# A change to a kernel

A Trainium2 kernel in raw Bass. Each change is traced through the code before it is run; then its result is given, and at the end why.

## The kernel

This version passes the check below. Parts that the changes do not touch are left out, as marked.

~~~python
from contextlib import ExitStack
import numpy as np
import concourse.bass as bass
from concourse import mybir
F32 = mybir.dt.float32
F32R = mybir.dt.float32r
U32 = mybir.dt.uint32
ALU = mybir.AluOpType
ACT = mybir.ActivationFunctionType
AX = mybir.AxisListType
P = 128
NB, L, D = 4, 512, 128
NT = L // P
NS = 64
NC = 3
TAPS = 4
NH = 2
HA, DH, G, J = 16, 8, 4, 4
S = 77
E, FC = 8, 2
U = E * FC
EPS = 1e-5
UNDERFLOW = -110.0
LOG_TERMS = 8
SCALE = float(DH) ** -0.5
CW, CB, ALOG, DTB, DSK, BQ, BK, BV = 0, 12, 15, 17, 19, 21, 25, 29
NSMALL = 30
IDENT, TRI, LAST, ONES, MQ, MK, KEEP, IND, SELC, IOTA = 0, 128, 256, 384, 512, 513, 514, 515, 531, 539
NCST = 547
WZ, WX, WDT = 0, 256, 640
# ... lines 31 to 48 left out
def decoder_kernel(nc, x_feat, x_tok, ctx_feat, small, cst, bo_row, w_in, w_out, wq, wk, wv, wo,
                   router, w1, v1, w2, out):
    with ExitStack() as ctx:
        def sb(name, shape, dt=F32):
            return ctx.enter_context(nc.sbuf_tensor(name, shape, dt))
        def sem(name):
            return ctx.enter_context(nc.semaphore(name))
# ... lines 56 to 75 left out
        ones = con[:, ONES:ONES + P]
        cwh = sb("cwh", [P, NC * TAPS + NC])
        sel = sb("sel", [P, HA + E], F32R)
        aexp = sb("aexp", [P, NH])
        dtx = sb("dtx", [P, 5, NB * NT * NH])
        dta = sb("dta", [P, NB * NT * NH])
        sc = sb("sc", [P, NB, 4, NT * NH])
        kc = sb("kc", [P, NB, G, S], F32R)
        vc = sb("vc", [S, NB, D])
        half = sb("half", [P, NT])
        kst = sb("kst", [P, HA, S], F32R)
        vst = sb("vst", [P, HA, 32])
        scb = sb("scb", [P, 4, NT * NH])
        xt = sb("xt", [P, NT, D])
        raw = sb("raw", [P, NC, TAPS - 1 + L])
        acc = sb("acc", [P, NC, L])
        xs = sb("xs", [P, NC, L])
        gz = sb("gz", [P, NH, L])
        dd = sb("dd", [P, NH, L])
        bw = sb("bw", [P, NH, NT - 1, NS])
        st = sb("st", [NS, NH, NT - 1, D])
# ... lines 97 to 131 left out
        gm = x2c = rsum
        q32 = dd
        x1bo = res[0]
        def xtok(h, c):
            return raw[:, h, TAPS - 1 + c * P:TAPS - 1 + (c + 1) * P]
        F = [ctx.enter_context(nc.psum_tensor(f"front{i}", [P, 512], F32)) for i in range(4)]
        M = [ctx.enter_context(nc.psum_tensor(f"moe{i}", [P, 512], F32)) for i in range(3)]
        Y = ctx.enter_context(nc.psum_tensor("moe_y", [P, 512], F32))
        ld_x, ld_tok, ld_late, ld_ctx, ld_w, ld_c, ld_moe = (sem(n) for n in (
            "ld_x", "ld_tok", "ld_late", "ld_ctx", "ld_w", "ld_c", "ld_moe"))
        c_low, stored = sem("c_low"), sem("stored")
        su = {n: sem(f"su_{n}") for n in (
            "high", "low", "taps", "dt_p", "dt_x", "dt_neg", "dt_exp", "log1p", "dt", "dta", "aexp",
            "cs_p", "cs", "end_p", "end_d", "end_exp", "end_w", "total", "key_p", "key32", "keyH",
            "keyS", "key_in", "val_p", "val_in", "zero", "sel", "moeH", "moeL", "half")}
        counts = dict(
            proj=5, csb=2, xtT=2, btT=1, gdot=1, upd=2, ydot=2, wout_d=1, x1T=1, qdot=4, tsc=16,
            mT=1, ksc=HA, pv=4, wo_d=1, x2T=1, logit=1, ab=2 * U, w2d=U,
            raw_c=3, tap0=3, tanh_c=3, tanh_z=2, ecs_r=2, dec=2, xtok_r=2, x1h=1, q32_r=4, mt_r=1,
            prob=HA, attb_r=1, x2h=1, x2c_r=1, lexp=1, tanh_m=U, ye_r=E,
            conv=9, xs_r=3, gz_r=2, dd_r=8, bw_r=6, gm_r=1, m_r=8, s_r=6, y1_r=2,
            res0=1, res1=1, stat0=4, stat1=4, stat2=4, mv0=4, mv1=4, mv2=4,
            norm0=4, norm1=4, norm2=4, x1l=1, qh_r=4, qst_r=4, tmax=16, msplit=3,
            att_r=1, rs_r=1, x2l=1, lgv=10, topv=16, moe_u=U, moe_h=U,
            scb_r=1, copies=8, csd_r=2, yg_r=2, bo_r=1, eps0=1, eps1=1, eps2=1, rstd0=1, rstd1=1, rstd2=1,
            yadd=E,
        )
        done = {n: sem(n) for n in counts}
        def reach(eng, name, b, k, alone=False):
            if k <= 0:
                return
            v = counts[name] * b + k
            if not isinstance(v, int):
                if alone:
                    v = eng.to_reg(v)
                    eng.wait_ge(ld_c, 32)
                eng.wait_ge(done[name], v)
            elif v > 0:
                eng.wait_ge(done[name], v)
        def row(b):
            return bass.ds(b * L, L)
        block = ctx.enter_context(nc.Block())
        LAST_TAP = (2, 0, 1)
        AT_CONV, AT_SCAN, AT_GATE, AT_NORM1, AT_QUERY, AT_MAX, AT_SCORE, AT_SUM = (
            range(0, 2), range(2, 4), range(4, 5), range(5, 7), range(7, 8), range(8, 10), range(10, 14),
            range(14, 16))
        @block.sync
        def _(sp):
            sp.dma_start(win, w_in).then_inc(ld_w, 16)
            sp.dma_start(con[:, :], cst).then_inc(ld_c, 16)
            sp.dma_start(sm[:, :], small).then_inc(ld_c, 16)
            sp.dma_start(xf[:, :], x_feat).then_inc(ld_x, 16)
            sp.dma_start(cx, ctx_feat).then_inc(ld_ctx, 16)
            sp.dma_start(wqk[:, 1, :], wk).then_inc(ld_ctx, 16)
            sp.dma_start(wqk[:, 0, :], wq).then_inc(ld_ctx, 16)
            sp.dma_start(wvs[:, :], wv).then_inc(ld_ctx, 16)
            sp.dma_start(wout[:, :, :], w_out).then_inc(ld_late, 16)
            sp.dma_start(bo[:, :], bo_row).then_inc(ld_late, 16)
            sp.dma_start(wos[:, :], wo).then_inc(ld_late, 16)
            sp.dma_start(wr[:, :], router).then_inc(ld_late, 16)
            sp.dma_start(w1s[:, 0, :], w1).then_inc(ld_moe, 16)
            sp.dma_start(w1s[:, 1, :], v1).then_inc(ld_moe, 16)
            sp.dma_start(w2s[:, :, :], w2).then_inc(ld_moe, 16)
            def load_tokens(b):
                reach(sp, "res0", b - 1, 1)
                sp.dma_start(xt[:, :, :], x_tok[:, b, :, :]).then_inc(ld_tok, 16)
            def lower_c(b):
                reach(sp, "csd_r", b - 1, 2)
                reach(sp, "gdot", b - 1, 1)
                reach(sp, "xs_r", b, 1)
                sp.dma_start(clow[:, :], xs[NS:P, 2, :]).then_inc(c_low, 16)
            def store(b):
                reach(sp, "norm2", b, 4)
                sp.dma_start(out[:, b, :, :], res[2][:, :, :]).then_inc(stored, 16)
            load_tokens(0)
            lower_c(0)
            with sp.Fori(1, NB) as b:
                load_tokens(b)
                lower_c(b)
                store(b - 1)
                total = sp.to_reg(16 * b)
                sp.wait_ge(ld_c, 32)
                sp.wait_ge(stored, total)
            store(NB - 1)
            sp.wait_ge(stored, 16 * NB)
        @block.tensor
        def _(pe):
            def split3(o, wH, wL, xH, xL, signal):
                pe.matmul(o, wH, xH, start=True, stop=False)
                pe.matmul(o, wH, xL, start=False, stop=False)
                pe.matmul(o, wL, xH, start=False, stop=True).then_inc(signal, 1)
            def setup():
                pe.wait_ge(ld_x, 16)
                pe.wait_ge(ld_w, 16)
                for t in range(NB * NT):
                    mm = pe.matmul(F[0][:, NH * t:NH * t + NH], xf[:, t * P:(t + 1) * P],
                                   win[:, WDT:WDT + NH], start=True, stop=True)
                mm.then_inc(su["dt_p"], 1)
                pe.wait_ge(ld_c, 32)
                pe.wait_ge(su["dta"], 2)
                pe.matmul(F[1][:, 0:NB * NT * NH], tri, dta[:, :], start=True, stop=True).then_inc(su["cs_p"], 1)
                pe.wait_ge(su["cs"], 1)
                pe.matmul(F[2][:, 0:NB * NT * NH].rearrange("p (b c) -> p b c", b=NB), last,
                          sc[:, :, 0, :], start=True, stop=True).then_inc(su["end_p"], 1)
                pe.wait_ge(su["high"], 6)
                pe.wait_ge(su["low"], 6)
                pe.wait_ge(su["end_d"], 1)
                pe.wait_ge(su["total"], 1)
                for g in range(G):
                    split3(F[g][:, 0:NB * S], wkH[:, g * P:(g + 1) * P], wkL[:, g * P:(g + 1) * P],
                           cxH, cxL, su["key_p"])
                for b in range(NB):
                    mm = pe.matmul(M[0][0:S, b * D:(b + 1) * D], cx[:, b * S:(b + 1) * S], wvs[:, :],
                                   start=True, stop=True)
                mm.then_inc(su["val_p"], 1)
# ... lines 247 to 274 left out
            def experts_end(m):
                down(m, U - 2)
                down(m, U - 1)
            def units(m, which):
                if m is not None:
                    for u in which:
                        unit(m, u)
# ... lines 282 to 286 left out
            def front(b, m):
                def project(bank, col):
                    split3(F[bank][:, :], winH[:, col:col + P], winL[:, col:col + P],
                           xfH[:, row(b)], xfL[:, row(b)], done["proj"])
# ... lines 291 to 293 left out
                for h in range(NH):
                    reach(pe, "tap0", b, 1 + h)
                    for c in range(NT):
                        col = scb[:, 0, NH * c + h:NH * c + h + 1]
                        mm = pe.matmul(F[1 + h][:, c * P:(c + 1) * P], col.to_broadcast([P, P]), ident,
                                       start=True, stop=True)
                    mm.then_inc(done["csb"], 1)
                if m is not None:
                    columns(m)
# ... lines 303 to 308 left out
                for h in range(NH):
                    reach(pe, "xs_r", b, h + 2)
                    reach(pe, "gz_r", b, h + 1)
                    for c in range(NT):
                        mm = pe.transpose(F[(3, 0)[h]][:, c * P:(c + 1) * P], xs[:, h, c * P:(c + 1) * P], ident)
                    mm.then_inc(done["xtT"], 1)
                reach(pe, "dd_r", b, 4, alone=True)
                reach(pe, "ecs_r", b, 1, alone=True)
                for c in range(NT - 1):
                    mm = pe.transpose(F[1][:, c * NS:(c + 1) * NS], xs[0:NS, 2, c * P:(c + 1) * P], ident[0:NS, 0:NS])
                mm.then_inc(done["btT"], 1)
                pe.wait_ge(c_low, 16 * (b + 1))
                reach(pe, "dd_r", b, 8)
                reach(pe, "ecs_r", b, 2)
                for c in range(NT):
                    mm = pe.matmul(F[2][:, c * P:(c + 1) * P], xs[0:NS, 2, c * P:(c + 1) * P],
                                   clow[:, c * P:(c + 1) * P], start=True, stop=True)
                mm.then_inc(done["gdot"], 1)
                units(m, AT_SCAN)
                reach(pe, "bw_r", b, 6)
                reach(pe, "xtok_r", b, 2)
                for h in range(NH):
                    for c in range(NT - 1):
                        mm = pe.matmul(F[(1, 3)[h]][0:NS, c * P:(c + 1) * P], bw[:, h, c, :],
                                       xtok(h, c), start=True, stop=True)
                    mm.then_inc(done["upd"], 1)
                for h in range(NH):
                    reach(pe, "m_r", b, 4 * h + 4)
                    reach(pe, "csd_r", b, h + 1)
                    for c in range(NT):
                        o = F[(0, 2)[h]][:, c * P:(c + 1) * P]
                        mm = pe.matmul(o, xtok(h, c), dd[:, h, c * P:(c + 1) * P],
                                       start=True, stop=(c == 0))
                        if c:
                            reach(pe, "s_r", b, NH * c if c < NT - 1 else 6)
# ... lines 344 to 347 left out
                reach(pe, "yg_r", b, 2)
                for t in range(NT):
                    for h in range(NH):
                        mm = pe.matmul(F[1][:, t * D:(t + 1) * D], y1[:, h, t * P:(t + 1) * P],
                                       wout[:, h, :], start=(h == 0), stop=(h == NH - 1))
                mm.then_inc(done["wout_d"], 1)
                units(m, AT_NORM1)
                reach(pe, "norm0", b, 4)
                for t in range(NT):
                    mm = pe.transpose(F[3][:, t * P:(t + 1) * P], x1[:, t, :], ident)
                mm.then_inc(done["x1T"], 1)
                reach(pe, "x1h", b, 1)
                reach(pe, "x1l", b, 1)
                for g in range(G):
# ... lines 362 to 365 left out
                for i in range(NT * G):
# ... lines 367 to 373 left out
                    pe.matmul(F[g][:, 0:J * S], qst[:, g, t * P:(t + 1) * P],
                              kst[:, J * g:J * g + J, :].rearrange("p j s -> p (j s)"),
                              start=True, stop=True).then_inc(done["tsc"], 1)
                reach(pe, "msplit", b, 3)
                for t in range(NT):
# ... lines 379 to 382 left out
                def scores(h):
                    i = h % 2
                    reach(pe, "prob", b, h - 1)
                    pe.matmul(F[i][0:S, :], kst[:, h, :], qst[:, h // J, :], start=True, stop=False)
                    pe.matmul(F[i][0:S, :], sel[:, h:h + 1].to_broadcast([P, S]), mt[:, :],
                              start=False, stop=True).then_inc(done["ksc"], 1)
                def values(g):
                    reach(pe, "prob", b, J * g + J)
                    if g == 0:
                        reach(pe, "copies", b, 8)
                    for o, w in ((F[2], lambda h: vst[:, h, :]), (F[3], lambda h: ones[:, 32 * g:32 * g + 32])):
                        for j in range(J):
                            mm = pe.matmul(o[32 * j:32 * j + 32, :], w(J * g + j), pr[:, g % 2, j, :],
                                           start=(g == 0), stop=(g == G - 1))
                    mm.then_inc(done["pv"], 1)
                for h in range(HA):
                    scores(h)
                    g, j = divmod(h, J)
                    if j == 1:
                        units(m, AT_SCORE[g:g + 1])
                        if g:
                            values(g - 1)
                values(G - 1)
                units(m, AT_SUM)
                if m is not None:
                    experts_end(m)
                reach(pe, "attb_r", b, 1)
                for t in range(NT):
                    mm = pe.matmul(F[0][:, t * D:(t + 1) * D], att[:, t * P:(t + 1) * P], wos[:, :],
                                   start=True, stop=True)
                mm.then_inc(done["wo_d"], 1)
            setup()
            pe.wait_ge(su["key32"], G)
            pe.wait_ge(ld_late, 64)
            pe.wait_ge(su["zero"], 5)
# ... lines 418 to 431 left out
        def _(act):
            def setup():
                act.wait_ge(ld_w, 16)
                act.activation(winH[:, WZ:WX], win[:, WZ:WX], ACT.Copy, scale=0.5).then_inc(su["high"], 1)
                act.activation(winH[:, WX:WDT], win[:, WX:WDT], ACT.Copy).then_inc(su["high"], 1)
                act.wait_ge(ld_x, 16)
                act.activation(xfH[:, :], xf[:, :], ACT.Copy).then_inc(su["high"], 1)
                act.wait_ge(ld_c, 32)
                act.activation(aexp[:, :], sm[:, ALOG:ALOG + NH], ACT.Exp).then_inc(su["aexp"], 1)
                act.wait_ge(su["dt_neg"], 1)
                act.activation(dtx[:, 1, :], dtx[:, 1, :], ACT.Exp).then_inc(su["dt_exp"], 1)
                act.wait_ge(su["end_d"], 1)
                act.activation(sc[:, :, 2, :], sc[:, :, 2, :], ACT.Exp).then_inc(su["end_exp"], 1)
                act.wait_ge(su["end_p"], 1)
                act.activation(sc[:, :, 3, :], F[2][:, 0:NB * NT * NH].rearrange("p (b c) -> p b c", b=NB),
                               ACT.Exp).then_inc(su["total"], 1)
                act.wait_ge(ld_ctx, 64)
                act.activation(cxH, cx, ACT.Copy).then_inc(su["high"], 1)
                act.activation(wkH, wqk[:, 1, :], ACT.Copy).then_inc(su["high"], 1)
                act.activation(wqH[:, :], wqk[:, 0, :], ACT.Copy).then_inc(su["high"], 1)
                for g in range(G):
                    act.wait_ge(su["key_p"], g + 1)
                    if g:
                        act.wait_ge(su["keyS"], g)
                    act.activation(k32, F[g][:, 0:NB * S], ACT.Identity,
                                   bias=sm[:, BK + g:BK + g + 1]).then_inc(su["key32"], 1)
                act.wait_ge(su["taps"], 1)
            def setup_experts():
                act.wait_ge(ld_moe, 48)
                act.activation(w1H[:, 0, :], w1s[:, 0, :], ACT.Copy, scale=0.5).then_inc(su["moeH"], 1)
                act.activation(w1H[:, 1, :], w1s[:, 1, :], ACT.Copy).then_inc(su["moeH"], 1)
            def expert_out(m, e):
# ... lines 464 to 476 left out
            def units(m, which):
                if m is not None:
                    for u in which:
                        unit(m, u)
            def experts_end(m):
                expert_out(m, E - 2)
                expert_out(m, E - 1)
            def columns(m):
                reach(act, "x2T", m, 1)
                act.activation(x2H[:, :], F[0][:, :], ACT.Copy).then_inc(done["x2h"], 1)
                act.copy(x2c[:, :], F[0][:, :]).then_inc(done["x2c_r"], 1)
            def router(m):
                reach(act, "lgv", m, 2)
                act.activation(lg[:, 1, :, :], lg[:, 0, :, :], ACT.Exp).then_inc(done["lexp"], 1)
            def front(b, m):
                for i in range(NC):
                    reach(act, "proj", b, i + 1)
                    reach(act, "conv", b - 1, 9)
                    act.activation(raw[:, i, TAPS - 1:], F[1 + i][:, :], ACT.Copy).then_inc(done["raw_c"], 1)
                    reach(act, "xs_r", b - 1, 3)
                    act.activation(acc[:, i, :], F[1 + i][:, :], ACT.Identity,
                                   bias=cwh[:, NC * TAPS + i:NC * TAPS + i + 1],
                                   scale=cwh[:, TAPS * i + 3:TAPS * i + 4]).then_inc(done["tap0"], 1)
                for h in range(NH):
                    reach(act, "csb", b, h + 1)
                    reach(act, "csd_r", b - 1, 2)
                    act.activation(ecs[:, h, :], F[1 + h][0:NS, :], ACT.Exp).then_inc(done["ecs_r"], 1)
                if m is not None:
                    columns(m)
                for h in range(NH):
                    reach(act, "proj", b, 4 + h)
                    reach(act, "gz_r", b - 1, 2)
                    act.activation(gz[:, h, :], F[(3, 0)[h]][:, :], ACT.Tanh).then_inc(done["tanh_z"], 1)
                units(m, AT_CONV[0:1])
                if m is not None:
                    router(m)
                for k, i in enumerate(LAST_TAP):
                    reach(act, "conv", b, 7 + k)
                    act.activation(xs[:, i, :], acc[:, i, :], ACT.Tanh).then_inc(done["tanh_c"], 1)
                units(m, AT_CONV[1:])
                for h in range(NH):
                    reach(act, "dd_r", b, 4 * h + 4)
                    act.activation(dd[:, h, :], dd[:, h, :], ACT.Exp).then_inc(done["dec"], 1)
                for h in range(NH):
                    reach(act, "xtT", b, h + 1)
                    act.copy(raw[:, h, TAPS - 1:], F[(3, 0)[h]][:, :]).then_inc(done["xtok_r"], 1)
                units(m, AT_SCAN)
                units(m, AT_GATE)
                units(m, AT_NORM1)
                reach(act, "x1T", b, 1)
                act.activation(x1H[:, :], F[3][:, :], ACT.Copy).then_inc(done["x1h"], 1)
                for g in range(G):
                    reach(act, "qdot", b, g + 1)
                    reach(act, "qst_r", b, g - 1)
                    act.activation(q32[:, g % 2, :], F[g][:, :], ACT.Identity,
                                   bias=sm[:, BQ + g:BQ + g + 1]).then_inc(done["q32_r"], 1)
                units(m, AT_QUERY)
                units(m, AT_MAX)
                reach(act, "mT", b, 1)
                act.activation(mt[0:2 * HA, :], F[0][0:2 * HA, :], ACT.Copy).then_inc(done["mt_r"], 1)
                for h in range(HA):
                    g, j = divmod(h, J)
                    reach(act, "ksc", b, h + 1)
                    if g >= 2 and j == 0:
                        reach(act, "pv", b, g - 1)
                    act.activation(pr[0:S, g % 2, j, :], F[h % 2][0:S, :], ACT.Exp, scale=SCALE).then_inc(done["prob"], 1)
                    if j == 1:
                        units(m, AT_SCORE[g:g + 1])
                units(m, AT_SUM)
                if m is not None:
                    experts_end(m)
                reach(act, "att_r", b, 1)
                act.activation(att[:, :], att[:, :], ACT.Identity, bias=sm[:, BV:BV + 1]).then_inc(done["attb_r"], 1)
            setup()
            setup_experts()
# ... lines 552 to 560 left out
        def _(dve):
            def f32(ap):
                return ap.bitcast(F32)
            def over(ap, n):
                return ap.unsqueeze(1).broadcast_to([ap.shape[0], n, ap.shape[1]])
# ... lines 566 to 582 left out
            def setup():
                dve.wait_ge(ld_c, 32)
                dve.tensor_scalar(cwh[:, :], sm[:, CW:CW + NC * TAPS + NC], 0.5, None, ALU.mult).then_inc(su["taps"], 1)
                dve.wait_ge(su["high"], 2)
                dve.scalar_tensor_tensor(winL[:, WZ:WX], win[:, WZ:WX], 0.5, f32(winH[:, WZ:WX]),
                                         ALU.mult, ALU.subtract).then_inc(su["low"], 1)
                dve.tensor_tensor(winL[:, WX:WDT], win[:, WX:WDT], f32(winH[:, WX:WDT]), ALU.subtract).then_inc(su["low"], 1)
                dve.wait_ge(su["dt_p"], 1)
                dve.tensor_tensor(dtx[:, 0, :].rearrange("p (t h) -> p t h", h=NH),
                                  F[0][:, 0:NB * NT * NH].rearrange("p (t h) -> p t h", h=NH),
                                  over(sm[:, DTB:DTB + NH], NB * NT), ALU.add).then_inc(su["dt_x"], 1)
                dve.wait_ge(su["dt_x"], 1)
                dve.scalar_tensor_tensor(dtx[:, 1, :], dtx[:, 0, :], -1.0, dtx[:, 0, :], ALU.mult, ALU.min).then_inc(su["dt_neg"], 1)
                dve.wait_ge(su["high"], 3)
                dve.tensor_tensor(xfL[:, :], xf[:, :], f32(xfH[:, :]), ALU.subtract).then_inc(su["low"], 1)
                log1p()
                dve.scalar_tensor_tensor(sc[:, :, 1, :], dtx[:, 0, :].rearrange("p (b c) -> p b c", b=NB), 0.0,
                                         dtx[:, 1, :].rearrange("p (b c) -> p b c", b=NB),
                                         ALU.max, ALU.add).then_inc(su["dt"], 1)
                dve.wait_ge(su["dt"], 1)
                dve.wait_ge(su["aexp"], 1)
                for b in range(NB):
                    i = dve.scalar_tensor_tensor(
                        dta[:, b * NT * NH:(b + 1) * NT * NH].rearrange("p (t h) -> p t h", h=NH),
                        sc[:, b, 1, :].rearrange("p (t h) -> p t h", h=NH), -1.0, over(aexp[:, :], NT),
                        ALU.mult, ALU.mult)
                i.then_inc(su["dta"], 1)
                dve.wait_ge(su["dta"], 1)
                dve.tensor_scalar(dta[:, :], dta[:, :], UNDERFLOW, None, ALU.max).then_inc(su["dta"], 1)
                dve.wait_ge(su["cs_p"], 1)
                dve.tensor_copy(sc[:, :, 0, :], F[1][:, 0:NB * NT * NH].rearrange("p (b c) -> p b c", b=NB)).then_inc(su["cs"], 1)
                dve.wait_ge(su["cs"], 1)
                dve.wait_ge(su["end_p"], 1)
                dve.tensor_tensor(sc[:, :, 2, :], F[2][:, 0:NB * NT * NH].rearrange("p (b c) -> p b c", b=NB),
                                  sc[:, :, 0, :], ALU.subtract).then_inc(su["end_d"], 1)
                dve.wait_ge(su["end_exp"], 1)
                dve.tensor_tensor(sc[:, :, 2, :], sc[:, :, 2, :], sc[:, :, 1, :], ALU.mult).then_inc(su["end_w"], 1)
                dve.wait_ge(su["high"], 6)
                dve.tensor_tensor(cxL, cx, f32(cxH), ALU.subtract).then_inc(su["low"], 1)
                dve.tensor_tensor(wkL, wqk[:, 1, :], f32(wkH), ALU.subtract).then_inc(su["low"], 1)
                dve.tensor_tensor(wqL[:, :], wqk[:, 0, :], f32(wqH[:, :]), ALU.subtract).then_inc(su["low"], 1)
                for g in range(G):
                    dve.wait_ge(su["key32"], g + 1)
                    if g:
                        dve.wait_ge(su["key_in"], g)
                    dve.tensor_copy(kH, k32).then_inc(su["keyH"], 1)
                    dve.wait_ge(su["keyH"], g + 1)
                    dve.scalar_tensor_tensor(kst0, f32(kH), con[:, MK:MK + 1], k32,
                                             ALU.mult, ALU.add).then_inc(su["keyS"], 1)
                    dve.wait_ge(su["keyS"], g + 1)
                    dve.tensor_scalar(kc[:, :, g, :], kst0.rearrange("p (b s) -> p b s", b=NB),
                                      con[:, KEEP:KEEP + 1], None, ALU.mult).then_inc(su["key_in"], 1)
                dve.wait_ge(su["val_p"], 1)
                dve.tensor_copy(vc[:, :, :], M[0][0:S, :].rearrange("p (b d) -> p b d", b=NB)).then_inc(su["val_in"], 1)
# ... lines 637 to 645 left out
            def units(m, which):
                if m is not None:
                    for u in which:
                        unit(m, u)
            def statistics(k, b):
                if k == 2:
                    reach(dve, "yadd", b, E)
                else:
                    reach(dve, f"res{k}", b, 1)
                for t in range(NT):
                    dve.bn_stats(bst[:, k, t, :], res[k][:, t, :]).then_inc(done[f"stat{k}"], 1)
                for t in range(NT):
                    reach(dve, f"stat{k}", b, t + 1, alone=True)
                    dve.bn_aggr(mv[:, k, t, :], bst[:, k, t, :]).then_inc(done[f"mv{k}"], 1)
            def normalise(k, b, out):
                reach(dve, f"mv{k}", b, NT)
                reach(dve, f"rstd{k}", b, 1)
                for t in range(NT):
                    dve.tensor_scalar(out[:, t, :], res[k][:, t, :], mv[:, k, t, 0:1], rstd[:, k, 1, t:t + 1],
                                      ALU.subtract, ALU.mult).then_inc(done[f"norm{k}"], 1)
            def front(b, m):
                if m is not None:
                    add_attention(m)
                for s, k in enumerate((2, 1, 0)):
# ... lines 670 to 674 left out
                    for i in range(NC) if s < 2 else LAST_TAP:
# ... lines 676 to 679 left out
                        dve.scalar_tensor_tensor(acc[:, i, :], raw[:, i, k:k + L], cwh[:, TAPS * i + k:TAPS * i + k + 1],
                                                 acc[:, i, :], ALU.mult, ALU.add).then_inc(done["conv"], 1)
                for h in range(NH):
                    reach(dve, "tanh_z", b, h + 1)
                    dve.scalar_tensor_tensor(gz[:, h, :], gz[:, h, :], 1.0, F[(3, 0)[h]][:, :],
                                             ALU.add, ALU.mult).then_inc(done["gz_r"], 1)
                units(m, AT_CONV[0:1])
                reach(dve, "scb_r", b, 1)
                for h in range(NH):
                    reach(dve, "csb", b, h + 1)
                    reach(dve, "ecs_r", b, h + 1)
                    for c in range(NT):
                        dve.tensor_scalar(dd[:, h, c * P:(c + 1) * P], F[1 + h][:, c * P:(c + 1) * P],
                                          scb[:, 0, NH * c + h:NH * c + h + 1], 0.0,
                                          ALU.subtract, ALU.min).then_inc(done["dd_r"], 1)
                if not isinstance(b, int):
                    dve.wait_ge(c_low, 16 * b)
                units(m, AT_CONV[1:2])
                for k, i in enumerate(LAST_TAP):
                    reach(dve, "tanh_c", b, k + 1)
                    dve.scalar_tensor_tensor(xs[:, i, :], xs[:, i, :], 1.0, acc[:, i, :],
                                             ALU.add, ALU.mult).then_inc(done["xs_r"], 1)
                if m is not None:
                    router(m)
                reach(dve, "btT", b, 1)
                for h in range(NH):
                    for c in range(NT - 1):
                        dve.tensor_scalar(bw[:, h, c, :], F[1][:, c * NS:(c + 1) * NS],
                                          scb[:, 2, NH * c + h:NH * c + h + 1], None, ALU.mult).then_inc(done["bw_r"], 1)
                reach(dve, "gdot", b, 1)
                dve.tensor_tensor(gm[:, :].rearrange("p (c q) -> p c q", c=NT),
                                  F[2][:, :].rearrange("p (c q) -> p c q", c=NT), over(tri, NT),
                                  ALU.mult).then_inc(done["gm_r"], 1)
                units(m, AT_SCAN)
                reach(dve, "gm_r", b, 1)
                for h in range(NH):
                    reach(dve, "dec", b, h + 1)
                    for c in range(NT):
                        q = slice(c * P, (c + 1) * P)
                        dve.scalar_tensor_tensor(dd[:, h, q], dd[:, h, q], scb[:, 1, NH * c + h:NH * c + h + 1],
                                                 gm[:, q], ALU.mult, ALU.mult).then_inc(done["m_r"], 1)
                for c in range(NT - 1):
                    for h in range(NH):
                        new = F[(1, 3)[h]][0:NS, c * P:(c + 1) * P]
                        if c == 0:
                            reach(dve, "upd", b, h + 1)
                            i = dve.tensor_copy(st[:, h, 0, :], new)
                        else:
                            reach(dve, "s_r", b, NH * (c - 1) + h + 1)
                            i = dve.scalar_tensor_tensor(st[:, h, c, :], st[:, h, c - 1, :],
                                                         scb[0:NS, 3, NH * c + h:NH * c + h + 1], new,
                                                         ALU.mult, ALU.add)
                        i.then_inc(done["s_r"], 1)
                for h in range(NH):
                    reach(dve, "ydot", b, h + 1)
                    dve.scalar_tensor_tensor(y1[:, h, :], xs[:, h, :], sm[:, DSK + h:DSK + h + 1],
                                             F[(0, 2)[h]][:, :], ALU.mult, ALU.add).then_inc(done["y1_r"], 1)
                units(m, AT_GATE)
                reach(dve, "wout_d", b, 1)
                dve.wait_ge(ld_tok, 16 * (b + 1))
                dve.tensor_tensor(res[0][:, :, :], F[1][:, :].rearrange("p (t d) -> p t d", t=NT),
                                  xt[:, :, :], ALU.add).then_inc(done["res0"], 1)
                statistics(0, b)
                units(m, AT_NORM1)
                normalise(0, b, x1)
                reach(dve, "x1h", b, 1)
                dve.tensor_tensor(x1L[:, :], F[3][:, :], f32(x1H[:, :]), ALU.subtract).then_inc(done["x1l"], 1)
                for g in range(G):
                    reach(dve, "q32_r", b, g + 1)
                    dve.tensor_copy(qst[:, g, :], q32[:, g % 2, :]).then_inc(done["qh_r"], 1)
                    reach(dve, "qh_r", b, g + 1)
                    dve.scalar_tensor_tensor(qst[:, g, :], f32(qst[:, g, :]), con[:, MQ:MQ + 1], q32[:, g % 2, :],
# ... lines 752 to 763 left out
                dve.tensor_copy(smHL[:, :, 0, :], f32(smH[:, :, :])).then_inc(done["msplit"], 1)
                dve.tensor_tensor(smHL[:, :, 1, :], smax[:, :, :], f32(smH[:, :, :]), ALU.subtract).then_inc(done["msplit"], 1)
                units(m, AT_MAX[1:])
                units(m, AT_SCORE)
                reach(dve, "pv", b, G)
                dve.reciprocal(rsum[:, :], F[3][:, :]).then_inc(done["rs_r"], 1)
                units(m, AT_SUM)
                reach(dve, "rs_r", b, 1)
                dve.tensor_tensor(att[:, :], F[2][:, :], rsum[:, :], ALU.mult).then_inc(done["att_r"], 1)
                if m is not None:
                    statistics(2, m)
            def add_attention(b):
                reach(dve, "wo_d", b, 1)
# ... lines 777 to 780 left out
            def low_columns(b):
                reach(dve, "x2h", b, 1)
                reach(dve, "x2c_r", b, 1)
                dve.tensor_tensor(x2L[:, :], F[0][:, :], f32(x2H[:, :]), ALU.subtract).then_inc(done["x2l"], 1)
            def per_expert(ap):
                return ap.unsqueeze(2).broadcast_to([P, NT, E])
            def router_logits(b):
# ... lines 788 to 790 left out
                reach(dve, "lgv", b, 1)
                dve.tensor_tensor(lg[:, 0, :, :], logits, per_expert(lmx[:, 0, :]), ALU.subtract).then_inc(done["lgv"], 1)
            def router(b):
                step = [2]
                def then(i, alone=False):
                    i.then_inc(done["lgv"], 1)
                    step[0] += 1
                    reach(dve, "lgv", b, step[0], alone)
                reach(dve, "lexp", b, 1)
                then(dve.tensor_reduce(lmx[:, 1, :], lg[:, 1, :, :], AX.X, ALU.add))
                then(dve.reciprocal(lmx[:, 2, :], lmx[:, 1, :]))
                then(dve.tensor_tensor(lg[:, 2, :, :], lg[:, 1, :, :], per_expert(lmx[:, 2, :]), ALU.mult), alone=True)
                for t in range(NT):
                    dve.max(top[:, t, :], lg[:, 2, t, :]).then_inc(done["topv"], 1)
                for t in range(NT):
                    reach(dve, "topv", b, t + 1, alone=True)
                    dve.max_index(topi[:, t, :], top[:, t, :], lg[:, 2, t, :]).then_inc(done["topv"], 1)
                reach(dve, "topv", b, 2 * NT)
                then(dve.tensor_copy(topf[:, :, :], topi[:, :, :]))
                then(dve.tensor_tensor(lmx[:, 1, :], top[:, :, 0], top[:, :, 1], ALU.add))
                then(dve.reciprocal(lmx[:, 3, :], lmx[:, 1, :]))
                iota = con[:, IOTA:IOTA + E]
                for t in range(NT):
                    dve.tensor_scalar(lg[:, 3, t, :], iota, topf[:, t, 0:1], None, ALU.is_equal).then_inc(done["topv"], 1)
                for t in range(NT):
                    reach(dve, "topv", b, 2 * NT + t + 1)
                    dve.scalar_tensor_tensor(lg[:, 3, t, :], iota, topf[:, t, 1:2], lg[:, 3, t, :],
                                             ALU.is_equal, ALU.add).then_inc(done["topv"], 1)
                reach(dve, "topv", b, 4 * NT)
                then(dve.tensor_tensor(lg[:, 4, :, :], lg[:, 2, :, :], lg[:, 3, :, :], ALU.mult))
                then(dve.tensor_tensor(lg[:, 5, :, :], lg[:, 4, :, :], per_expert(lmx[:, 3, :]), ALU.mult))
# ... lines 822 to 834 left out
        def _(pool):
            def setup():
                pool.memset(half[:, :], -0.5).then_inc(su["half"], 1)
                pool.memset(raw[:, :, 0:TAPS - 1], 0.0).then_inc(su["zero"], 1)
                pool.memset(kst[:, :, :].bitcast(F32), 0.0).then_inc(su["zero"], 1)
                pool.memset(vst[:, :, :], 0.0).then_inc(su["zero"], 1)
                pool.memset(mt[:, :].bitcast(F32), 0.0).then_inc(su["zero"], 1)
                pool.wait_ge(su["zero"], 4)
                pool.memset(pr[64:P, :, :, :], 0.0).then_inc(su["zero"], 1)
                pool.wait_ge(su["zero"], 5)
                pool.wait_ge(ld_c, 32)
                pool.tensor_copy(sel[:, :], con[:, IND:IND + HA + E]).then_inc(su["sel"], 1)
            def setup_experts():
                pool.wait_ge(su["moeH"], 1)
                pool.tensor_scalar(w1s[:, 0, :], w1s[:, 0, :], 0.5, None, ALU.mult).then_inc(su["half"], 1)
                pool.wait_ge(su["half"], 2)
                pool.tensor_tensor(w1L[:, 0, :], w1s[:, 0, :], w1H[:, 0, :].bitcast(F32), ALU.subtract).then_inc(su["moeL"], 1)
                pool.wait_ge(su["moeH"], 2)
                pool.tensor_tensor(w1L[:, 1, :], w1s[:, 1, :], w1H[:, 1, :].bitcast(F32), ALU.subtract).then_inc(su["moeL"], 1)
            def expert_add(m, e):
                reach(pool, "yadd", m, e)
# ... lines 856 to 860 left out
                pool.tensor_tensor(res[2][:, :, :], ye[:, e % 2, :].rearrange("p (t d) -> p t d", t=NT),
                                   res[1 if e == 0 else 2][:, :, :], ALU.add).then_inc(done["yadd"], 1)
            def unit(m, u):
                if u >= 4 and u % 2 == 0:
                    expert_add(m, u // 2 - 2)
            def experts_end(m):
                expert_add(m, E - 2)
                expert_add(m, E - 1)
                deviation(2, m)
                reach(pool, "rstd2", m, 1, alone=True)
                for t in range(NT):
                    pool.tensor_scalar(res[2][:, t, :], res[2][:, t, :], mv[:, 2, t, 0:1], rstd[:, 2, 1, t:t + 1],
                                       ALU.subtract, ALU.mult).then_inc(done["norm2"], 1)
            def units(m, which):
                if m is not None:
                    for u in which:
                        unit(m, u)
            def deviation(k, b):
                reach(pool, f"mv{k}", b, NT, alone=True)
                pool.tensor_scalar(rstd[:, k, 0, :], mv[:, k, :, 1], EPS, None, ALU.add).then_inc(done[f"eps{k}"], 1)
                reach(pool, f"eps{k}", b, 1)
                pool.tensor_tensor(rstd[:, k, 1, :], rstd[:, k, 0, :], half[:, :], ALU.pow).then_inc(done[f"rstd{k}"], 1)
            def front(b, m):
                if m is not None:
                    deviation(1, m)
                reach(pool, "wo_d", b - 1, 1)
                pool.tensor_copy(scb[:, :, :], sc[:, b, :, :]).then_inc(done["scb_r"], 1)
                if isinstance(b, int):
                    pool.wait_ge(su["key_in"], G)
                    pool.wait_ge(su["val_in"], 1)
                    pool.wait_ge(su["zero"], 3)
                reach(pool, "scb_r", b, 1)
                for j in range(J):
                    reach(pool, "copies", b, j)
                    rows = slice(32 * j, 32 * j + 32)
                    pool.tensor_copy(kst[rows, j:HA:J, :], kc[rows, b, :, :]).then_inc(done["copies"], 1)
                reach(pool, "copies", b, J)
                for g in range(G):
                    pool.tensor_copy(vst[0:S, J * g:J * g + J, DH * g:DH * g + DH],
                                     vc[:, b, 32 * g:32 * g + 32].rearrange("p (j d) -> p j d", j=J)).then_inc(done["copies"], 1)
                units(m, AT_CONV)
                pool.wait_ge(c_low, 16 * (b + 1))
                for h in range(NH):
                    reach(pool, "ecs_r", b, h + 1)
                    pool.tensor_tensor(ecs[:, h, :], clow[:, :], ecs[:, h, :], ALU.mult).then_inc(done["csd_r"], 1)
                units(m, AT_SCAN)
                for h in range(NH):
                    reach(pool, "y1_r", b, h + 1)
                    pool.tensor_tensor(y1[:, h, :], y1[:, h, :], gz[:, h, :], ALU.mult).then_inc(done["yg_r"], 1)
                units(m, AT_GATE)
                deviation(0, b)
                units(m, AT_NORM1)
                reach(pool, "norm0", b, NT)
                pool.tensor_tensor(x1bo[:, :, :], x1[:, :, :], bo[:, :].unsqueeze(1).broadcast_to([P, NT, D]),
                                   ALU.add).then_inc(done["bo_r"], 1)
                units(m, AT_QUERY)
                units(m, AT_MAX)
                units(m, AT_SCORE)
                units(m, AT_SUM)
                if m is not None:
                    experts_end(m)
            setup()
            pool.wait_ge(su["end_w"], 1)
            pool.wait_ge(su["total"], 1)
            pool.wait_ge(ld_late, 64)
            setup_experts()
            front(0, None)
            with pool.Fori(1, NB) as b:
                front(b, b - 1)
# ... lines 930 to 933 left out
def kernel(**inputs):
# ... lines 935 to 971 left out
    args = {k: nc.dram_tensor(k, v.shape, mybir.dt.from_np(v.dtype), kind="ExternalInput").ap()
            for k, v in arrays.items()}
    out = nc.dram_tensor("out", (P, NB, NT, D), F32, kind="ExternalOutput").ap()
# ... lines 975 to 978 left out
~~~

## The check

Each version is built for the chip and then run in the instruction-level simulator with its race detector on. The run must end, and the outputs must be finite and agree with the reference within bounds. A version can fail by a data race, a semaphore race, a deadlock, NaN or inf, wrong values, a read of memory that it has not written, or a refusal by the build. The simulator fills memory that was never written with NaN and refuses most reads of bytes that still belong to an earlier tile. The race detector takes semaphore waits and drains, with what follows from them, as order. Queue order serves between TensorE's matmuls and transposes, except in the row-tile case below; on another engine it does not order a compute instruction's write after an earlier compute instruction's read, whatever the distance. It also counts as data races, when nothing orders them, two engines on one PSUM bank and 32-partition quadrant, reads included; two matmuls from different row tiles of one tiling mode into one bank and quadrant; and two Pool instructions in which different Q7 cores both read or both write the same 16 partitions, the cores being counted from each operand's start partition. A wait on an engine's compute instruction covers its earlier compute instructions. Most reads of SBUF or PSUM bytes last written under another tensor's name are refused, padding included.

## Change 1, to the kernel above

~~~diff
--- before.py
+++ after.py
@@ -79,13 +79,13 @@
         aexp = sb("aexp", [P, NH])
         dtx = sb("dtx", [P, 5, NB * NT * NH])
         dta = sb("dta", [P, NB * NT * NH])
-        sc = sb("sc", [P, NB, 4, NT * NH])
+        sc = sb("sc", [P, NB, 5, NT * NH])
         kc = sb("kc", [P, NB, G, S], F32R)
         vc = sb("vc", [S, NB, D])
         half = sb("half", [P, NT])
         kst = sb("kst", [P, HA, S], F32R)
         vst = sb("vst", [P, HA, 32])
-        scb = sb("scb", [P, 4, NT * NH])
+        scb = sb("scb", [P, 5, NT * NH])
         xt = sb("xt", [P, NT, D])
         raw = sb("raw", [P, NC, TAPS - 1 + L])
         acc = sb("acc", [P, NC, L])
@@ -142,14 +142,14 @@
         c_low, stored = sem("c_low"), sem("stored")
         su = {n: sem(f"su_{n}") for n in (
             "high", "low", "taps", "dt_p", "dt_x", "dt_neg", "dt_exp", "log1p", "dt", "dta", "aexp",
-            "cs_p", "cs", "end_p", "end_d", "end_exp", "end_w", "total", "key_p", "key32", "keyH",
+            "cs_p", "cs", "end_p", "end_d", "end_exp", "minus", "total", "key_p", "key32", "keyH",
             "keyS", "key_in", "val_p", "val_in", "zero", "sel", "moeH", "moeL", "half")}
         counts = dict(
             proj=5, csb=2, xtT=2, btT=1, gdot=1, upd=2, ydot=2, wout_d=1, x1T=1, qdot=4, tsc=16,
             mT=1, ksc=HA, pv=4, wo_d=1, x2T=1, logit=1, ab=2 * U, w2d=U,
             raw_c=3, tap0=3, tanh_c=3, tanh_z=2, ecs_r=2, dec=2, xtok_r=2, x1h=1, q32_r=4, mt_r=1,
             prob=HA, attb_r=1, x2h=1, x2c_r=1, lexp=1, tanh_m=U, ye_r=E,
-            conv=9, xs_r=3, gz_r=2, dd_r=8, bw_r=6, gm_r=1, m_r=8, s_r=6, y1_r=2,
+            conv=9, xs_r=3, gz_r=2, bw_r=6, gm_r=1, m_r=8, s_r=6, y1_r=2,
             res0=1, res1=1, stat0=4, stat1=4, stat2=4, mv0=4, mv1=4, mv2=4,
             norm0=4, norm1=4, norm2=4, x1l=1, qh_r=4, qst_r=4, tmax=16, msplit=3,
             att_r=1, rs_r=1, x2l=1, lgv=10, topv=16, moe_u=U, moe_h=U,
@@ -172,9 +172,10 @@
             return bass.ds(b * L, L)
         block = ctx.enter_context(nc.Block())
         LAST_TAP = (2, 0, 1)
-        AT_CONV, AT_SCAN, AT_GATE, AT_NORM1, AT_QUERY, AT_MAX, AT_SCORE, AT_SUM = (
-            range(0, 2), range(2, 4), range(4, 5), range(5, 7), range(7, 8), range(8, 10), range(10, 14),
-            range(14, 16))
+        AT_CONV, AT_SCAN, AT_GATE, AT_NORM, AT_QUERY, AT_MAX, AT_SCORE = (
+            range(0, 3), range(3, 5), range(5, 6), range(6, 8), range(8, 9), range(9, 11), range(11, 16))
+        def at_score(g):
+            return AT_SCORE[2 * g:2 * g + 2] if g < 2 else AT_SCORE[g + 2:g + 3]
         @block.sync
         def _(sp):
             sp.dma_start(win, w_in).then_inc(ld_w, 16)
@@ -312,14 +313,12 @@
                     for c in range(NT):
                         mm = pe.transpose(F[(3, 0)[h]][:, c * P:(c + 1) * P], xs[:, h, c * P:(c + 1) * P], ident)
                     mm.then_inc(done["xtT"], 1)
-                reach(pe, "dd_r", b, 4, alone=True)
-                reach(pe, "ecs_r", b, 1, alone=True)
+                reach(pe, "dec", b, 1, alone=True)
                 for c in range(NT - 1):
                     mm = pe.transpose(F[1][:, c * NS:(c + 1) * NS], xs[0:NS, 2, c * P:(c + 1) * P], ident[0:NS, 0:NS])
                 mm.then_inc(done["btT"], 1)
                 pe.wait_ge(c_low, 16 * (b + 1))
-                reach(pe, "dd_r", b, 8)
-                reach(pe, "ecs_r", b, 2)
+                reach(pe, "dec", b, 2)
                 for c in range(NT):
                     mm = pe.matmul(F[2][:, c * P:(c + 1) * P], xs[0:NS, 2, c * P:(c + 1) * P],
                                    clow[:, c * P:(c + 1) * P], start=True, stop=True)
@@ -351,7 +350,7 @@
                         mm = pe.matmul(F[1][:, t * D:(t + 1) * D], y1[:, h, t * P:(t + 1) * P],
                                        wout[:, h, :], start=(h == 0), stop=(h == NH - 1))
                 mm.then_inc(done["wout_d"], 1)
-                units(m, AT_NORM1)
+                units(m, AT_NORM)
                 reach(pe, "norm0", b, 4)
                 for t in range(NT):
                     mm = pe.transpose(F[3][:, t * P:(t + 1) * P], x1[:, t, :], ident)
@@ -399,11 +398,10 @@
                     scores(h)
                     g, j = divmod(h, J)
                     if j == 1:
-                        units(m, AT_SCORE[g:g + 1])
+                        units(m, at_score(g))
                         if g:
                             values(g - 1)
                 values(G - 1)
-                units(m, AT_SUM)
                 if m is not None:
                     experts_end(m)
                 reach(pe, "attb_r", b, 1)
@@ -507,22 +505,29 @@
                     reach(act, "proj", b, 4 + h)
                     reach(act, "gz_r", b - 1, 2)
                     act.activation(gz[:, h, :], F[(3, 0)[h]][:, :], ACT.Tanh).then_inc(done["tanh_z"], 1)
+                reach(act, "scb_r", b, 1)
+                for h in range(NH):
+                    for c in range(NT):
+                        i = act.activation(dd[:, h, c * P:(c + 1) * P], F[1 + h][:, c * P:(c + 1) * P], ACT.Exp,
+                                           bias=scb[:, 4, NH * c + h:NH * c + h + 1])
+                    i.then_inc(done["dec"], 1)
                 units(m, AT_CONV[0:1])
                 if m is not None:
                     router(m)
                 for k, i in enumerate(LAST_TAP):
                     reach(act, "conv", b, 7 + k)
                     act.activation(xs[:, i, :], acc[:, i, :], ACT.Tanh).then_inc(done["tanh_c"], 1)
-                units(m, AT_CONV[1:])
-                for h in range(NH):
-                    reach(act, "dd_r", b, 4 * h + 4)
-                    act.activation(dd[:, h, :], dd[:, h, :], ACT.Exp).then_inc(done["dec"], 1)
+                units(m, AT_CONV[1:2])
+                units(m, AT_CONV[2:])
                 for h in range(NH):
                     reach(act, "xtT", b, h + 1)
-                    act.copy(raw[:, h, TAPS - 1:], F[(3, 0)[h]][:, :]).then_inc(done["xtok_r"], 1)
+                    for c in range(NT):
+                        i = act.mul(xtok(h, c), F[(3, 0)[h]][:, c * P:(c + 1) * P],
+                                    scb[:, 1, NH * c + h:NH * c + h + 1])
+                    i.then_inc(done["xtok_r"], 1)
                 units(m, AT_SCAN)
                 units(m, AT_GATE)
-                units(m, AT_NORM1)
+                units(m, AT_NORM)
                 reach(act, "x1T", b, 1)
                 act.activation(x1H[:, :], F[3][:, :], ACT.Copy).then_inc(done["x1h"], 1)
                 for g in range(G):
@@ -541,8 +546,7 @@
                         reach(act, "pv", b, g - 1)
                     act.activation(pr[0:S, g % 2, j, :], F[h % 2][0:S, :], ACT.Exp, scale=SCALE).then_inc(done["prob"], 1)
                     if j == 1:
-                        units(m, AT_SCORE[g:g + 1])
-                units(m, AT_SUM)
+                        units(m, at_score(g))
                 if m is not None:
                     experts_end(m)
                 reach(act, "att_r", b, 1)
@@ -615,8 +619,7 @@
                 dve.wait_ge(su["end_p"], 1)
                 dve.tensor_tensor(sc[:, :, 2, :], F[2][:, 0:NB * NT * NH].rearrange("p (b c) -> p b c", b=NB),
                                   sc[:, :, 0, :], ALU.subtract).then_inc(su["end_d"], 1)
-                dve.wait_ge(su["end_exp"], 1)
-                dve.tensor_tensor(sc[:, :, 2, :], sc[:, :, 2, :], sc[:, :, 1, :], ALU.mult).then_inc(su["end_w"], 1)
+                dve.tensor_scalar(sc[:, :, 4, :], sc[:, :, 0, :], -1.0, None, ALU.mult).then_inc(su["minus"], 1)
                 dve.wait_ge(su["high"], 6)
                 dve.tensor_tensor(cxL, cx, f32(cxH), ALU.subtract).then_inc(su["low"], 1)
                 dve.tensor_tensor(wkL, wqk[:, 1, :], f32(wkH), ALU.subtract).then_inc(su["low"], 1)
@@ -684,23 +687,16 @@
                     dve.scalar_tensor_tensor(gz[:, h, :], gz[:, h, :], 1.0, F[(3, 0)[h]][:, :],
                                              ALU.add, ALU.mult).then_inc(done["gz_r"], 1)
                 units(m, AT_CONV[0:1])
-                reach(dve, "scb_r", b, 1)
-                for h in range(NH):
-                    reach(dve, "csb", b, h + 1)
-                    reach(dve, "ecs_r", b, h + 1)
-                    for c in range(NT):
-                        dve.tensor_scalar(dd[:, h, c * P:(c + 1) * P], F[1 + h][:, c * P:(c + 1) * P],
-                                          scb[:, 0, NH * c + h:NH * c + h + 1], 0.0,
-                                          ALU.subtract, ALU.min).then_inc(done["dd_r"], 1)
                 if not isinstance(b, int):
                     dve.wait_ge(c_low, 16 * b)
-                units(m, AT_CONV[1:2])
                 for k, i in enumerate(LAST_TAP):
                     reach(dve, "tanh_c", b, k + 1)
                     dve.scalar_tensor_tensor(xs[:, i, :], xs[:, i, :], 1.0, acc[:, i, :],
                                              ALU.add, ALU.mult).then_inc(done["xs_r"], 1)
+                units(m, AT_CONV[1:2])
                 if m is not None:
                     router(m)
+                units(m, AT_CONV[2:])
                 reach(dve, "btT", b, 1)
                 for h in range(NH):
                     for c in range(NT - 1):
@@ -716,8 +712,8 @@
                     reach(dve, "dec", b, h + 1)
                     for c in range(NT):
                         q = slice(c * P, (c + 1) * P)
-                        dve.scalar_tensor_tensor(dd[:, h, q], dd[:, h, q], scb[:, 1, NH * c + h:NH * c + h + 1],
-                                                 gm[:, q], ALU.mult, ALU.mult).then_inc(done["m_r"], 1)
+                        dve.scalar_tensor_tensor(dd[:, h, q], dd[:, h, q], 1.0,
+                                                 gm[:, q], ALU.min, ALU.mult).then_inc(done["m_r"], 1)
                 for c in range(NT - 1):
                     for h in range(NH):
                         new = F[(1, 3)[h]][0:NS, c * P:(c + 1) * P]
@@ -740,8 +736,9 @@
                 dve.tensor_tensor(res[0][:, :, :], F[1][:, :].rearrange("p (t d) -> p t d", t=NT),
                                   xt[:, :, :], ALU.add).then_inc(done["res0"], 1)
                 statistics(0, b)
-                units(m, AT_NORM1)
+                units(m, AT_NORM[0:1])
                 normalise(0, b, x1)
+                units(m, AT_NORM[1:])
                 reach(dve, "x1h", b, 1)
                 dve.tensor_tensor(x1L[:, :], F[3][:, :], f32(x1H[:, :]), ALU.subtract).then_inc(done["x1l"], 1)
                 for g in range(G):
@@ -767,7 +764,6 @@
                 units(m, AT_SCORE)
                 reach(dve, "pv", b, G)
                 dve.reciprocal(rsum[:, :], F[3][:, :]).then_inc(done["rs_r"], 1)
-                units(m, AT_SUM)
                 reach(dve, "rs_r", b, 1)
                 dve.tensor_tensor(att[:, :], F[2][:, :], rsum[:, :], ALU.mult).then_inc(done["att_r"], 1)
                 if m is not None:
@@ -881,10 +877,10 @@
                 reach(pool, f"eps{k}", b, 1)
                 pool.tensor_tensor(rstd[:, k, 1, :], rstd[:, k, 0, :], half[:, :], ALU.pow).then_inc(done[f"rstd{k}"], 1)
             def front(b, m):
-                if m is not None:
-                    deviation(1, m)
                 reach(pool, "wo_d", b - 1, 1)
                 pool.tensor_copy(scb[:, :, :], sc[:, b, :, :]).then_inc(done["scb_r"], 1)
+                if m is not None:
+                    deviation(1, m)
                 if isinstance(b, int):
                     pool.wait_ge(su["key_in"], G)
                     pool.wait_ge(su["val_in"], 1)
@@ -909,18 +905,18 @@
                     pool.tensor_tensor(y1[:, h, :], y1[:, h, :], gz[:, h, :], ALU.mult).then_inc(done["yg_r"], 1)
                 units(m, AT_GATE)
                 deviation(0, b)
-                units(m, AT_NORM1)
+                units(m, AT_NORM)
                 reach(pool, "norm0", b, NT)
                 pool.tensor_tensor(x1bo[:, :, :], x1[:, :, :], bo[:, :].unsqueeze(1).broadcast_to([P, NT, D]),
                                    ALU.add).then_inc(done["bo_r"], 1)
                 units(m, AT_QUERY)
                 units(m, AT_MAX)
                 units(m, AT_SCORE)
-                units(m, AT_SUM)
                 if m is not None:
                     experts_end(m)
             setup()
-            pool.wait_ge(su["end_w"], 1)
+            pool.wait_ge(su["minus"], 1)
+            pool.wait_ge(su["end_exp"], 1)
             pool.wait_ge(su["total"], 1)
             pool.wait_ge(ld_late, 64)
             setup_experts()
~~~

### Trace

1. Hunks in order.
- `sc` and `scb` grow from 4 to 5 slots.
- `su["end_w"]` becomes `su["minus"]`, and `done["dd_r"]` goes.
- Unit ranges: CONV 0-2, SCAN 3-4, GATE 5, NORM 6-7, QUERY 8, MAX 9-10, SCORE 11-15; `at_score(g)` is new.
- PE: `dd_r` and `ecs_r` waits become `dec` waits before `btT` (F[1]) and `gdot` (F[2]); NORM and score units renamed; SUM units removed.
- ACT: `dec` reads F[1], F[2] directly with bias `scb[:, 4]`, earlier; `xtok` is scaled by `scb[:, 1]`; units regrouped.
- DVE setup: the `sc[:, :, 2]` product goes; `sc[:, :, 4]` is written.
- DVE front: the `dd` subtraction block and its waits go; units 1 and 2 move; `m_r` uses min 1.0; NORM is split around `normalise`; SUM goes.
- Pool: the `scb` copy moves before `deviation(1, m)`; NORM and SUM edits; start waits changed.

2. Is the algebra kept? Before, `dd` was exp(min(F - cs, 0)), then times dt, then times `gm`. Now it is exp(F + (-cs)), then `ALU.min` with 1.0, then times `gm`. Since exp is monotone, the clamp is equivalent. The dt factor moves to `act.mul(xtok(h, c), ..., scb[:, 1, NH*c+h])`. Partition p of `xtok` is the source token, the same partition that `dd` had when it was the moving operand. `upd` uses `bw` times `xtok`: `bw` loses dt (slot 2 is now only the exponential) and `xtok` gains it. dt appears once in each product, and the skip term reads `xs`, which is unscaled.

3. Can the unclamped exponent matter? Where q < p, F - cs is positive, up to the decay accumulated over 128 tokens. If it exceeds about 88, Exp gives +inf in `dd`. The next reader is `scalar_tensor_tensor(dd, dd, 1.0, gm, min, mult)`: min(inf, 1) = 1, and the masked `gm` is 0, so the product is 0. No inf times 0 is formed, because min comes first. PE reads `dd` only after `m_r`. An infinite intermediate would therefore not reach an output. The input sizes are not printed, so whether it occurs at all stays open.

4. Who writes the new slot? `dve.tensor_scalar(sc[:, :, 4, :], sc[:, :, 0, :], -1.0, ...)` follows `dve.wait_ge(su["cs"], 1)`, so its read is ordered. Pool waits `minus` 1, `end_exp` 1 and `total` 1. `minus` covers DVE's earlier writes of slots 0 and 1; `end_exp` covers slot 2; `total` covers slot 3. All five slots are ordered before the copy into `scb`. Growth is 128 + 32 bytes per partition.

5. Is ACT's read of `scb` ordered? `reach(act, "scb_r", b, 1)` stands before `dec`, with target b+1: 1, 2, ..., 4. `xtok` comes later on the same engine. Pool rewrites `scb` after `wo_d` of b-1; PE issues `wo_d` after `attb_r`, which ACT signals after both reads. A [P,1] fp32 bias is legal for ACTIVATE; the Trainium skill says scale may be a per-partition pointer too, and `tap0` already passes one. `act.mul` with such an operand is the same form.

6. Which waits vanish with DVE's `dd` block? `scb_r`, `csb` and `ecs_r`. DVE still reads `scb[:, 2]` and `scb[0:NS, 3]`. Before them comes `btT`; PE reached `dec` 1 before `btT`, and ACT reached `scb_r` before `dec`. That chain supplies the lost order. `m_r` waits `dec` itself.

7. PSUM: F[1] and F[2] are read by ACT for `ecs`, then by ACT for `dec`; `csb` 2 was waited in the `ecs` loop. DVE no longer reads them there. PE overwrites F[1] after `dec` 2b+1 and F[2] after 2b+2; for b=0 these are 1 and 2, for b=3, 7 and 8. Each signal is on the fourth chunk of its head, after `ecs`. The bank sharing closes.

8. `dd` is also `q32`, and its first writer is now ACT instead of DVE. Could DVE still read `q32` of b-1? ACT ended b-1 with `reach(act, "att_r", b, 1)`, a DVE instruction later than the `qst` reads, so those are covered. PE's `ydot` reads precede `x1T`, which ACT also waited. For b=0, setup views such as `k32` and `cx` are defined in left-out lines; whether any lies on `dd` cannot be read.

9. Is `raw` safe for four partial writes? `xtT` follows `xs_r`, hence the convolutions; the four `xtok` ranges tile 3..514 without touching the halo. `xtok_r` is on the last, and PE waits for 2.

10. Units: does any engine skip or cross one? `at_score`: g=0 gives 11,12; g=1 gives 13,14; g=2 gives 15; g=3 is empty. PE and ACT agree, while DVE and Pool take 11-15 in one go. CONV on DVE is 0, then `xs_r`, 1, router, 2; ACT is 0, `router`, the last taps, 1, 2. PE's call lies in left-out lines; the bodies of `unit` and `down` are left out too. Taking the constants (`ab=2*U`, three M banks, `experts_end` downs U-2 and U-1), a PE unit would need at most the previous unit from DVE. PE's unit 2 would need DVE unit 1, which needs `tanh_c` and ACT unit 1, and neither needs PE's `xtT`. No cycle there.

11. SCAN: unit 4 now brings Pool's `expert_add(m, 0)` before `y1*gz`. ACT does units 3 and 4 after `xtok`, PE before `upd`, DVE before `m_r`; gates come from the router, placed before unit 2 on DVE. NORM: Pool's `deviation(0, b)` precedes unit 6, so DVE's `normalise` between 6 and 7 can be met; PE's unit 7 would need DVE's 6, before `normalise`. PE waits `norm0` only after 6 and 7. Nothing waits backwards.

12. Pool's `scb` copy before `deviation(1, m)`: it needs only `wo_d` of b-1, and releases readers earlier. Later `reach(pool, "scb_r", b, 1)` still stands. `dd_r` and `end_w` have no printed use left.

13. No printed line gives a fault. The riskiest new access is ACT's write of `dd` from F[1] and F[2], closed by `csb`, `scb_r` and the previous `att_r`. Remaining doubts are overflow in Exp counted as a failure on the way, a hidden setup view on `dd`, and the hidden unit calls. The forecast is a pass.

Verdict before the run: it passes the check (chance of passing: 66 in 100).

### Result

The version produced NaN or inf.

~~~text
NonfiniteError: dt.float32@front2_set+128:[[512, 128], [1, 128]]_acted has 127 nonfinite elements, 0.775146484375%
~~~

## Trying a fix

Steps 3 and 13 left this overflow open; the message settles it. The refused value is the result of ACT's `ACT.Exp` on `front2` (`F[2]`, head 1) from column 128, chunk 1: 127 of 128 x 128 elements are nonfinite. The bank holds cs[q] and `scb[:, 4]` holds -cs[p], so q < p gives a positive exponent. One token of `dta` may reach `UNDERFLOW`, -110, and exp(110) exceeds fp32. DVE's `ALU.min` with 1.0 comes after the refusal. The change dropped the clamp in front of Exp. A repair must bound the exponent first: ACT can form max(cs[p] - cs[q], 0) by Relu, wait for it, then take Exp with scale -1. That keeps the subtraction off DVE, unlike restoring its block.

~~~diff
--- before.py
+++ after.py
@@ -150,5 +150,5 @@
             raw_c=3, tap0=3, tanh_c=3, tanh_z=2, ecs_r=2, dec=2, xtok_r=2, x1h=1, q32_r=4, mt_r=1,
             prob=HA, attb_r=1, x2h=1, x2c_r=1, lexp=1, tanh_m=U, ye_r=E,
-            conv=9, xs_r=3, gz_r=2, bw_r=6, gm_r=1, m_r=8, s_r=6, y1_r=2,
+            conv=9, xs_r=3, gz_r=2, dd_r=2, bw_r=6, gm_r=1, m_r=8, s_r=6, y1_r=2,
             res0=1, res1=1, stat0=4, stat1=4, stat2=4, mv0=4, mv1=4, mv2=4,
             norm0=4, norm1=4, norm2=4, x1l=1, qh_r=4, qst_r=4, tmax=16, msplit=3,
@@ -509,7 +509,10 @@
                 for h in range(NH):
                     for c in range(NT):
-                        i = act.activation(dd[:, h, c * P:(c + 1) * P], F[1 + h][:, c * P:(c + 1) * P], ACT.Exp,
-                                           bias=scb[:, 4, NH * c + h:NH * c + h + 1])
-                    i.then_inc(done["dec"], 1)
+                        i = act.activation(dd[:, h, c * P:(c + 1) * P], F[1 + h][:, c * P:(c + 1) * P], ACT.Relu,
+                                           bias=scb[:, 0, NH * c + h:NH * c + h + 1], scale=-1.0)
+                    i.then_inc(done["dd_r"], 1)
+                for h in range(NH):
+                    reach(act, "dd_r", b, h + 1)
+                    act.activation(dd[:, h, :], dd[:, h, :], ACT.Exp, scale=-1.0).then_inc(done["dec"], 1)
                 units(m, AT_CONV[0:1])
                 if m is not None:
~~~

Exp now gets only values at or below zero, so its result stays within 0 and 1, and causal entries keep their value. `dd_r` counts two per pass and orders each in-place Exp after the four Relu writes of its head; `dec` still follows every read of `F[1]` and `F[2]`. Slot 4 stays written but unread. The remaining risks are a hidden setup view on `dd`, the regrouped units in left-out lines, and a race that the early stop hid. Chance of passing: 76 in 100.

The patched version passed the check.

The run confirms that bounding the exponent removes the refusal; nothing was run on a chip. The patch cures the fault and gives up the direct Exp out of PSUM: each chunk now takes a Relu first, and a wait on `dd_r` is added. "Slot 4 stays written but unread" is true of `scb` only: Pool's copy still reads `sc[:, :, 4, :]`. That slot, its `minus` product and DVE's `ALU.min` with 1.0 could be cleared away, if Pool's wait on `minus` goes with them.

## Why change 1 failed

The check lists NaN or inf as a failure, and the message shows that here they were refused in an instruction's result, where they arise, before a later instruction could mask them. The refusal names an activation's result, not a kernel output. Before the change, DVE's `ALU.subtract, ALU.min` with 0.0 held the argument at or below zero ahead of Exp.

On a chip (not run) the min precedes the product with `gm`, so an infinity would become 1; likely only the checker objects.

The trace in hindsight. Step 3 reached the right line. It asked whether the unclamped exponent matters, and concluded "An infinite intermediate would therefore not reach an output". That tests the wrong thing: the infinity counts when ACT produces it. Step 13 listed exactly this doubt and still forecast a pass. Its "No printed line gives a fault" is false: the printed `ACT.Exp` with `bias=scb[:, 4, ...]` is the faulty line.

Step 3 also left the size open because the inputs are not printed, and spoke only of decay accumulated over 128 tokens. The printed `UNDERFLOW = -110.0`, used in `dve.tensor_scalar(dta[:, :], dta[:, :], UNDERFLOW, None, ALU.max)`, shows that the kernel allows for single steps that deep; one such step passes 88.7.

Step 2's "equivalent" holds for the final values only. The patched version makes the clamp come first again, on ACT.

To carry over. When a clamp moves from before an Exp to after it, bound the Exp's argument on the masked side too, using printed limits such as `UNDERFLOW`. If the check rejects non-finite intermediates, a later min does not excuse the overflow.
